# A change to a kernel

A Trainium2 kernel in raw Bass. Each change is traced through the code before it is run; then its result is given, and at the end why.

## The inputs

From the reference program:

~~~python
kernel_name = 'mk_gps_d1_gnn_r8_c30f04'
~~~

The reference program's inputs, by name, type and shape:

~~~text
x: float32 [1250, 512]
src: int32 [20000]
dst: int32 [20000]
L0_gnn_eps: float32 []
L0_gnn_W1: float32 [512, 1024]
L0_gnn_b1: float32 [1024]
L0_gnn_g1: float32 [1024]
L0_gnn_be1: float32 [1024]
L0_gnn_W2: float32 [1024, 512]
L0_gnn_b2: float32 [512]
L0_gnn_g2: float32 [512]
L0_gnn_be2: float32 [512]
L0_mix_Wq: float32 [512, 512]
L0_mix_bq: float32 [512]
L0_mix_Wk: float32 [512, 512]
L0_mix_bk: float32 [512]
L0_mix_Wv: float32 [512, 512]
L0_mix_bv: float32 [512]
L0_mix_Wp: float32 [512, 512]
L0_mix_bp: float32 [512]
L0_ffn_hash_proj: float32 [4, 512, 64]
L0_ffn_W1: float32 [64, 512, 256]
L0_ffn_W2: float32 [64, 256, 512]
~~~

## The kernel

This version passes the check below. Parts that the changes do not touch are left out, as marked.

~~~python
import concourse.bass as bass
from concourse import mybir
from contextlib import ExitStack
F32 = mybir.dt.float32
I32 = mybir.dt.int32
U32 = mybir.dt.uint32
BF16 = mybir.dt.bfloat16
F16 = mybir.dt.float16
F32R = mybir.dt.float32r
ALU = mybir.AluOpType
ACT = mybir.ActivationFunctionType
AX = mybir.AxisListType
N = 1250
NT = 10
D = 512
HID = 1024
NE = 20000
ET = 157
WIN = 28
WKEY = NT * WIN
ATW = N + WIN
OHG = 4
SPREAD = 15
BATCH = [(0, 1), (1, 3), (3, 6), (6, 10)]
NX, NY = 9, 6
CH = [(0, 418), (418, 416), (834, 416)]
NEXP = 64
CAP = 156
def rows(i):
    return min(128, N - 128 * i)
def edge_groups():
    out, t = [], 0
    while t < ET:
        m = 1
        while m < 4 and t + m < ET:
            a, b = 128 * t, min(128 * (t + m + 1), NE)
            if N * (b * b - a * a) > 20 * NE * NE:
                break
            m += 1
        out.append((t, m))
        t += m
    return out
GRP = edge_groups()
NG = len(GRP)
def front_schedule():
    due = []
    def at(t, *step):
        due.append((t, len(due), step))
# ... lines 49 to 63 left out
    for i in range(NT):
        k = begin + pair * i
        xt = k - (3.0 if i else 1.5)
        at(xt - 1.2, "xn", i)
        at(xt, "xt", i)
# ... lines 69 to 89 left out
    for c in range(3):
        base = first + 10 * turn * c
        for i in range(NT):
# ... lines 93 to 95 left out
            at(base + turn * i, "agg", c, i)
        zb = base + (3.5 if c else 2.5)
        at((first - 7, first - 3.5, first + 9)[c], "z", c)
        at((first - 6, first - 2.5, first + 10)[c], "zr", c)
# ... lines 100 to 125 left out
GROUPS = [(0, 4), (4, 8), (8, NT)]
ARGMAX = [(0, 6), (6, NT)]
STATS = [(0, 6), (6, NT)]
def route_order():
    order = [("lgp", i) for i in range(5)]
    for i in range(6):
        order += [("rt", i), ("lgt", i)] if i < 5 else [("lgp", i), ("lgt", i), ("rt", i)]
        order += [("lgc", i), ("xac", i), ("sta", i)]
    order += [("rv", 0), ("am", 0)]
    for i in (6, 7):
        order += [("rt", i), ("xac", i)]
    for i in range(6, NT):
        order += [("lgp", i), ("lgt", i), ("lgc", i)]
    order += [("rs", 0), ("sta", 6), ("sta", 7), ("am", 1)] + [("nrm", i) for i in range(4)]
    for i in (8, 9):
        order += [("rt", i), ("xac", i)]
    order += [("pick",), ("nrm", 4), ("nrm", 5), ("sta", 8), ("sta", 9), ("rv", 1), ("rs", 1)]
    return order + [("nrm", i) for i in range(6, NT)]
def bank_plan(order):
    filled, plan = [0] * 8, {}
    def fill(key, *banks):
        for b in banks:
            filled[b] += 1
        plan[key] = [(b, filled[b]) for b in banks]
    mix, nb = 0, 0
    for step in order:
        kind = step[0]
# ... lines 153 to 168 left out
        elif kind == "agg" and step[2] == NT - 1:
            fill(("agg", step[1]), *(range(4) if step[1] == 1 else range(4, 8)))
        elif kind == "zb":
            fill(step, *(range(4, 8) if step[1] == 1 else range(4)))
        elif kind in ("flag", "z"):
            fill(step, 6 if kind == "flag" else (4, 5, 0)[step[1]])
        elif kind == "kvt":
            fill(step, 0)
        elif kind in ("m", "p"):
# ... lines 178 to 184 left out
    for t in range(4):
        keys += [("h2", t, c) for c in range(3)]
        keys += [("xat", t - 1, g) for g in range(3)] if t else []
        keys += ["hpm"] if t == 1 else []
    keys += [("xat", 3, g) for g in range(3)]
    keys += [({"lgp": "lg", "rt": "rt"}[step[0]], step[1]) for step in route_order() if step[0] in ("lgp", "rt")]
    for key in keys:
        fill(key, nb % 8)
# ... lines 193 to 195 left out
        nb += 1
    for step in expert_order():
        r = step[1]
        fill(step, {"tr": 0, "up": 2, "down": 4, "hid": 6}[step[0]] + r % 2)
    return plan
def expert_order():
    order = [("tr", 0)]
    for r in range(32):
        order += [("tr", r + 1)] if r + 1 < 32 else []
        order.append(("up", r))
        order += [("down", r - 1)] if r >= 2 else []
        order.append(("hid", r))
        order += [("down", 0)] if r == 0 else []
    return order + [("down", 31)]
def gnn_mix_moe(nc, x_in, edg_in, chk_in, low_in, w1g, w2g, wqkvp, hp_in, vec_in, brow_in, cst_in, we_in, out):
    xn_d = nc.dram_tensor("xn_rows", [N, D], F32, kind="Internal").ap()
    xx_d = nc.dram_tensor("xx_rows", [N, D], F32, kind="Internal").ap()
    y_d = nc.dram_tensor("y_rows", [2 * N, D], F32, kind="Internal").ap()
    with ExitStack() as ctx:
        def sb(name, shape, dt=F32):
            return ctx.enter_context(nc.sbuf_tensor(name, shape, dt))
        def sem(name):
            return ctx.enter_context(nc.semaphore("s_" + name))
        mm, transpose = nc.tensor.matmul, nc.tensor.transpose
        V, A, G = nc.vector, nc.scalar, nc.gpsimd
        SPLIT, END = 20240, 44204
        cuts = [0, 5000, 10000, SPLIT, 27896, 32896, 36992, END]
        with ExitStack() as names:
            ROUND = [names.enter_context(nc.sbuf_tensor(f"ROUND_{q}", [128, cuts[q + 1] - cuts[q]], F32R))
                     for q in range(len(cuts) - 1)]
        BIG1 = sb("BIG1", [128, SPLIT])
        BIG2 = sb("BIG2", [128, END - SPLIT])
        def big(first, size):
            return BIG1[:, first:first + size] if first < SPLIT else BIG2[:, first - SPLIT:first - SPLIT + size]
        def rounded(first, size):
            q = max(k for k in range(len(ROUND)) if cuts[k] <= first)
            return ROUND[q][:, first - cuts[q]:first - cuts[q] + size]
        def by(ap, k):
            return ap.rearrange("p (k n) -> p k n", k=k)
        XA = sb("XA", [128, NT, D])
        CST = sb("CST", [128, 743])
        VEC = sb("VEC", [128, 45])
        XG4 = sb("XG4", [128, D])
        KSUM = sb("KSUM", [128, D])
        KVB = sb("KVB", [128, 4, 128])
        KSB = sb("KSB", [128, 4, 128])
        KS32 = sb("KS32", [128, 4, 32])
        EDG = sb("EDG", [128, 2, ET], I32)
        LOROW = sb("LOROW", [1, NG], I32)
        FLAG = sb("FLAG", [1, 4])
        FLAGI = sb("FLAGI", [1, 4], I32)
        EST = sb("EST", [128, 4])
        DC = sb("DC", [128, 2])
        IC = sb("IC", [128, 2], I32)
        ST = sb("ST", [128, NT, 6])
        MV = sb("MV", [128, NT, 2])
        RR = sb("RR", [128, NT])
        NM = sb("NM", [128, NT])
        RP1 = sb("RP1", [128, NT])
        BST = sb("BST", [128, 2, 3, 6])
        BMV = sb("BMV", [128, 2, 8])
        NBQ = sb("NBQ", [128, 4])
        BQ1 = sb("BQ1", [128, 4])
        OPE = sb("OPE", [128, 1])
        EPS = sb("EPS", [128, 1])
        TRIB = sb("TRIB", [128, 128], BF16)
        ONEB = sb("ONEB", [128, 128], BF16)
        TIDX = sb("TIDX", [128, 32], I32)
        SCIDX = sb("SCIDX", [128, 32], I32)
        PS = ctx.enter_context(nc.psum_tensor("PS", [128, 8, 512], F32))
        IDN = CST[:, 0:128]
        TRI = CST[:, 128:256]
        IOTA = CST[:, 256:544]
        BD = CST[:, 544:672]
        VAL = CST[:, 672:682]
        AID = CST[:, 682:702]
        ONE = CST[:, 742:743]
# ... lines 273 to 276 left out
        XT, HTL, HTH = by(big(XT0, 5000), 4), by(rounded(XT0, 5000), 4), by(rounded(XT0 + 5000, 5000), 4)
        HTHf = HTH.bitcast(F32)
        XN, XNL, XNH = by(big(XN0, 5120), NT), by(rounded(XN0, 5120), NT), by(rounded(XN0 + 5120, 5120), NT)
        XNHf, XNLf = XNH.bitcast(F32), XNL.bitcast(F32)
        AT16 = by(big(AT0, 6390).bitcast(F16), NT)
        ATR = [rounded(AT0 + 6400 + 418 * s, 418) for s in range(3)]
        QT = by(big(QT0, 5000), 4)
        QZL, QZH = by(rounded(QT0, 5000), 4), by(rounded(RW0, 5000), 4)
        QZHf = QZH.bitcast(F32)
        GTS = by(big(KK0, 2048), 4)
        TMP = by(big(TM0, 2048), 4)
        WV = by(big(TM0, 2048), 4)
        WK, WQ = by(big(RW0, 2048), 4), by(big(RW0 + 2048, 2048), 4)
        PHI = [TMP[:, 0, :], TMP[:, 2, :], big(KK0, 512), big(KK0 + 512, 512)]
        BK, BP = big(BR0, 512), KSB[:, :, :].rearrange("p r e -> p (r e)")
        KEYOH = big(XT0 + 5000, OHG * 2 * WKEY).bitcast(F16).rearrange("p (g m w) -> p g m w", g=OHG, m=4)
        SRCOH = big(XT0 + 7240, OHG * 256).bitcast(F16).rearrange("p (g m w) -> p g m w", g=OHG, m=4)
        KEYF, SMF, NSM = (big(XT0 + 8264 + ET * q, ET) for q in range(3))
        IOTA16 = big(XT0 + 8740, 144).bitcast(F16)
        DIF = by(big(XT0 + 8884, 512).bitcast(F16), 8)
        WP = by(big(OH0, 2048), 4)
        CHK = by(big(KK0, 2 * ET).bitcast(I32), 2)
        SELB = big(XT0 + 9868, 128)
        KBI, REL, ORD = (big(XT0 + 9396 + ET * q, ET) for q in range(3))
        FRWi = big(KK0 + 2 * ET, ET)[0:1, :].bitcast(I32)
        ZR = [XG4[:, 0:418], KVB[:, :, :].rearrange("p r e -> p (r e)")[:, 0:418], XG4[:, 0:418]]
        ML, MH = by(rounded(AT0, 2048), 4), by(rounded(AT0 + 2048, 2048), 4)
# ... lines 304 to 314 left out
        HP = by(big(XT0 + 5000, 1024), 4)
        ZERO = KVB[:, :, :].rearrange("p r e -> p (r e)")
        XNF = XN
        GXW = big(TM0, 512)
        OHW = big(TM0 + 512, 256)
        IOTAW = IOTA[:, 0:250]
        TM2 = by(big(40720, 2048), 4)
        RB = big(42768, 1152)
        XX = [TM2[:, 0, :], XG4[:, :], *(a[:, :, :].rearrange("p r e -> p (r e)") for a in (KSB, KVB))]
        RT = big(XT0, 4608)
        LG = big(41232, 2560).rearrange("p (a e) -> p a e", a=4 * NT)
        WIN1, WIN2 = (big(43792 + 160 * q, 160).rearrange("p (i a b) -> p i a b", i=NT, a=4) for q in range(2))
        IOTB, REV = big(44112, 32).bitcast(BF16), big(44144, 32).bitcast(BF16)
        AHL = big(44176, 20).bitcast(BF16)
        AHI, ALO = AHL[:, 0:20], AHL[:, 20:40]
        S1 = big(18312, 1928)
        off = [0]
        def scr(n):
            off[0] += n
            return S1[:, off[0] - n:off[0]]
        IOTAQ = scr(64).bitcast(F16)
        BEFORE = scr(16).rearrange("p (a b) -> p a b", a=4)
        SAME = scr(20)
        MX, IR, RANK = scr(40), scr(40), scr(40)
        PICK = scr(80).rearrange("p (i k h) -> p i k h", i=NT, k=2)
        REST = scr(20)
        SEL = scr(10).bitcast(BF16)
        SELI, ODDI = scr(20).bitcast(I32), scr(20).bitcast(I32)
        ODD, SIGN, BASE, PAIR = scr(20), scr(20), scr(20), scr(20)
        RAW, POSf, QS = scr(20), scr(20), scr(20)
        QP = scr(10).bitcast(F16)
        OHS = scr(320).bitcast(BF16).rearrange("p (i e) -> p i e", i=NT)
        EQB = scr(768).bitcast(BF16).rearrange("p (a e) -> p a e", e=NEXP)
        OHE = RT[:, 0:640].bitcast(BF16).rearrange("p (i k e) -> p i k e", i=NT, k=2)
        PRD = RT[:, 640:1920].rearrange("p (i k e) -> p i k e", i=NT, k=2)
        LQ = RT[:, 1920:3200].bitcast(BF16).rearrange("p (a q) -> p a q", a=20)
        RP, RPH, RPL = (RT[:, 3200 + 320 * q:3520 + 320 * q].bitcast(BF16).rearrange("p (a r) -> p a r", a=20)
                        for q in range(3))
        VIDX = RT[:, 4200:4264].rearrange("p (a r) -> p a r", a=2)
        RT5 = [RT[:, q:q + D] for q in range(0, 4608, D)]
        XG = [TM2[:, 0, :], TM2[:, 1, :], TM2[:, 2, :], XG4[:, :], *RT5[0:NX - 4]]
        HG = S1[:, 900:1412].rearrange("p (s d) -> p s d", s=2)
        HT = TM2[:, 3, :].rearrange("p (s d) -> p s d", s=2)
        XTT = [a[:, :, :].rearrange("p r e -> p (r e)") for a in (KSB, KVB)]
        YS = [RB[:, 0:512], RB[:, 512:1024], *RT5[NX - 4:NX + NY - 6]]
        YL = big(6024, 10240).rearrange("p (i a d) -> p i a d", i=NT, a=2)
        yv = y_d.rearrange("(t a) d -> t a d", a=2)
        ring = [big(q, 2048) for q in [6024, 16264, *range(8072, 14217, 2048), *range(20240, 38673, 2048)]]
        NR = len(ring)
        def slot(e):
            return e if e < NR else slot(2 * ((e - NR) // 2) + (e - NR) % 2)
        order = front_schedule()
        plan = bank_plan(order)
        ro = expert_order()
        def at_of(key):
            return plan[key][0]
        full = [sem(f"full{b}") for b in range(8)]
        moved = [sem(f"moved{b}") for b in range(8)]
        sd_row = [sem(f"d_row{i}") for i in range(NT)]
        sd_edg, sd_cst, sd_vec, sd_brow, sd_w1, sd_hp, sd_w2, sd_yz, sd_out = (
            sem("d_" + n) for n in ("edg", "cst", "vec", "brow", "w1", "hp", "w2", "yz", "out"))
        sd_w = {n: sem("d_w" + n) for n in "kvqp"}
        sd_xxs = [sem(f"d_xxs{q}") for q in range(4)]
        sd_we = [sem(f"d_we{q}") for q in range(NR)]
        sd_xg = [sem(f"d_xg{q}") for q in range(NX)]
        sd_ys = [sem(f"d_ys{q}") for q in range(NY)]
        (s_pool, s_key, s_dif, s_oh, s_soa, s_sod, s_koh, s_st, s_sq, s_rr, s_xn, s_xh, s_xl, s_res0, s_kr, s_ke,
         s_phi, s_ksum, s_g, s_ope, s_qr, s_qe, s_q, s_atr, s_agg, s_hth, s_htl, s_qz, s_qzl,
         s_kvt, s_mh) = (
            sem(n) for n in ("pool", "key", "dif", "oh", "soa", "sod", "koh", "st", "sq", "rr", "xn", "xh", "xl", "res0",
                             "kr", "ke", "phi", "ksum", "g", "ope", "qr", "qe", "q", "atr",
                             "agg", "hth", "htl", "qz", "qzl", "kvt", "mh"))
        (s_link, s_w1h, s_w1s, s_w2s, s_nv, s_ns, s_nb, s_relu, s_h1h, s_h1s, s_rv, s_rs, s_nrm, s_nrm2, s_sel, s_par, s_lgz, s_ohs, s_lq,
         s_tidx, s_res, s_most) = (
            sem(n) for n in ("link", "w1h", "w1s", "w2s", "nv", "ns", "nb", "relu", "h1h", "h1s", "rv", "rs", "nrm", "nrm2", "sel",
                             "par", "lgz", "ohs", "lq", "tidx", "res", "most"))
        fu = {n: sem("fu_" + n) for n in
              ("load", "idx", "w", "row", "xt", "xc", "up", "gelu", "down", "yc", "sc", "xg", "ys", "hid", "dve", "tab", "end")}
        ra = {n: sem("ra_" + n) for n in ("one", "sum", "end", "x", "t", "u", "s")}
        ra.update({n: fu[n] for n in ("idx", "row", "dve")})
        M2 = CAP - 64
        EX = big(20240, 2048)
        L2 = big(22288, 20 * M2).rearrange("p (a q) -> p a q", a=20)
        R2F = big(24336, 20 * NEXP).rearrange("p (a e) -> p a e", a=20)
        V2 = big(26384, NEXP)[0:M2, :]
        V3 = big(26448, NEXP)[0:M2, :]
        T2 = big(26512, NEXP)[0:M2, :].bitcast(I32)
        S2 = big(26576, NEXP)[0:M2, :].bitcast(I32)
        IT, IS = big(26640, 1)[0:M2, :].bitcast(I32), big(26641, 1)[0:M2, :].bitcast(I32)
        DSTC, SRCC = EDG[:, 1, :], EDG[:, 0, :]
        NKEY = {"key": 1, "bad": 2, "flag": 3}
        TILES = [0] + [t + m for t, m in GRP]
        SRC_ON_ACT = [g % 3 != 0 for g in range(NG)]
        def stored(sems, last, n):
            return [(sems[q % n], 16 * (q // n + 1)) for q in range(max(0, last - n + 1), last + 1)]
        def conv_free(j):
            if j % NT == NT - 1:
                b, use = plan["agg", j // NT][3]
                return full[b], use
            return s_agg, (j // NT) * (NT - 1) + j % NT + 1
        def end_of_experts(eng):
            eng.wait_ge(s_res, 1)
            b, use = at_of(("down", 31))
            eng.wait_ge(full[b], use)
            for sm, value in stored(sd_ys, 31, NY):
                eng.wait_ge(sm, value)
        def tensor(pe):
            def products(o, ah, al, bh, bl, first, last):
                mm(o, ah, bh, start=first, stop=False)
                mm(o, ah, bl, start=False, stop=False)
                return mm(o, al, bh, start=False, stop=last)
            def bank(key):
                b, use = at_of(key)
                if use > 1:
                    pe.wait_ge(moved[b], use - 1)
                return b, use
            for step in order:
# ... lines 432 to 475 left out
                elif kind == "atm":
                    g, (b, use) = step[1], bank(("at", step[1]))
                    t0, m = GRP[g]
                    if SRC_ON_ACT[g]:
                        pe.wait_ge(s_soa, sum(SRC_ON_ACT[:g + 1]))
                    else:
                        pe.wait_ge(s_sod, TILES[g + 1] - sum(GRP[q][1] for q in range(g) if SRC_ON_ACT[q]))
                    for q in range(m):
# ... lines 484 to 587 left out
            def rows_of_x(f):
                pe.wait_ge(s_res0, NT)
                for g, (a, e) in enumerate(GROUPS):
                    b, use = bank(("xat", f, g))
                    for i in range(a, e):
                        ins = transpose(PS[:, b, 128 * (i - a):128 * (i - a) + rows(i)], XA[0:rows(i), i, 128 * f:128 * f + 128],
                                        IDN[0:rows(i), 0:rows(i)])
                    ins.then_inc(full[b], 1)
# ... lines 596 to 620 left out
            for step in route_order():
                kind = step[0]
                if kind in ("lgp", "lgt"):
# ... lines 624 to 628 left out
                    b, use = at_of(("lg", i))
                    for t in range(3) if kind == "lgp" else (3,):
                        bx, ux = at_of(("xat", t, g))
                        pe.wait_ge(moved[bx], ux)
                        ins = mm(PS[0:n, b, 0:256], H2[:, t, 128 * i:128 * i + n], HP[:, t, :], start=(t == 0), stop=(t == 3))
                    if kind == "lgt":
                        ins.then_inc(full[b], 1)
                elif kind == "rt":
                    i, n, (b, use) = step[1], rows(step[1]), bank(step)
                    bx, ux = at_of(("xat", 3, i // 4))
# ... lines 639 to 659 left out
                mm(PS[:, b, 0:32], LQ[:, j, :], RPH[:, j, :], start=(j == 0), stop=False)
                ins = mm(PS[:, b, 0:32], LQ[:, j, :], RPL[:, j, :], start=False, stop=(j == 19))
            ins.then_inc(full[b], 1)
            b, use = at_of("most")
            pe.wait_ge(moved[b], use - 1)
            pe.wait_ge(s_most, 1)
            transpose(PS[0:1, b, 0:128], EST[:, 3:4], IDN).then_inc(full[b], 1)
            for step in ro:
                kind, r, (b, use) = step[0], step[1], at_of(step)
                s = r % 2
                pe.wait_ge(moved[b], use - 1)
                if kind == "tr":
                    pe.wait_ge(sd_xg[r % NX], 16 * (r // NX + 1))
                    for k in range(4):
                        ins = transpose(PS[:, b, 128 * k:128 * k + 128], XG[r % NX][:, 128 * k:128 * k + 128], IDN)
                elif kind == "up":
                    bt, ut = at_of(("tr", r))
                    pe.wait_ge(moved[bt], ut)
                    for j in range(2):
                        e = 2 * r + j
                        pe.wait_ge(sd_we[e % NR], 16 * (e // NR + 1))
                    for k in range(4):
                        for j in range(2):
                            buf = ring[slot(2 * r + j)]
                            ins = mm(PS[64 * j:64 * j + 64, b, 0:256], XTT[s][:, 128 * k + 64 * j:128 * k + 64 * j + 64],
                                     buf[:, 256 * k:256 * k + 256], start=(k == 0), stop=(k == 3))
                elif kind == "hid":
                    bu, uu = at_of(("up", r))
                    pe.wait_ge(moved[bu], uu)
                    for f2 in range(2):
                        ins = transpose(PS[:, b, 128 * f2:128 * f2 + 128], HG[:, s, 128 * f2:128 * f2 + 128], IDN)
                else:
                    bh, uh = at_of(("hid", r))
                    pe.wait_ge(moved[bh], uh)
                    for f2 in range(2):
                        for j in range(2):
                            buf = ring[slot(2 * r + j)]
                            ins = mm(PS[64 * j:64 * j + 64, b, :], HT[:, s, 128 * f2 + 64 * j:128 * f2 + 64 * j + 64],
                                     buf[:, 1024 + 512 * f2:1024 + 512 * f2 + 512], start=(f2 == 0), stop=(f2 == 1))
                ins.then_inc(full[b], 1)
            end_of_experts(pe)
            most = pe.value_load(FLAGI[0:1, 1:2], min_val=0, max_val=2 * N)
            with pe.If(most >= 64):
                full_pe(pe)
        def vector(dve):
            done = [0]
            def link(ins):
                done[0] += 1
                ins.then_inc(s_link, 1)
                dve.wait_ge(s_link, done[0])
            KBIi, SMIi = KBI.bitcast(I32), ORD.bitcast(I32)
            dve.wait_ge(sd_cst, 16)
            V.tensor_copy(IOTA16, IOTA).then_inc(s_oh, 1)
            dve.wait_ge(s_pool, 1)
            for step in order:
# ... lines 715 to 741 left out
                elif kind == "st":
                    i, n = step[1], rows(step[1])
                    dve.wait_ge(sd_row[i], 16)
                    link(V.bn_stats(ST[0:n, i, :], XA[0:n, i, :]))
                    V.bn_aggr(MV[0:n, i, :], ST[0:n, i, :]).then_inc(s_st, 1)
                elif kind == "rr":
# ... lines 748 to 789 left out
                elif kind == "ata":
# ... lines 791 to 794 left out
                    if g:
                        bp, up = at_of(("at", g - 1))
                        dve.wait_ge(moved[bp], up)
                    else:
                        dve.wait_ge(s_pool, 2)
                    dve.wait_ge(full[b], use)
# ... lines 801 to 809 left out
                elif kind == "xl":
                    i, n = step[1], rows(step[1])
                    dve.wait_ge(s_xh, i + 1)
                    if i < NT - 1:
                        dve.wait_ge(s_g, i + 1)
                    else:
                        b, use = plan["gts"][3]
                        dve.wait_ge(full[b], use)
# ... lines 818 to 880 left out
                elif kind == "pa":
                    i, n, (b, use) = step[1], rows(step[1]), at_of(("p", step[1]))
                    dve.wait_ge(full[b], use)
                    V.scalar_tensor_tensor(XA[0:n, i, :], XA[0:n, i, :], RP1[0:n, i:i + 1], PS[0:n, b, :], ALU.mult,
                                           ALU.add).then_inc(moved[b], 1)
                elif kind == "w1l":
# ... lines 887 to 889 left out
            def residual(i):
                n, (b, use) = rows(i), at_of(("p", i))
                dve.wait_ge(moved[b], use)
                V.scalar_tensor_tensor(XA[0:n, i, :], XA[0:n, i, :], NM[0:n, i:i + 1], BP[0:n, :], ALU.add,
                                       ALU.add).then_inc(s_res0, 1)
            def norm(t, s, m, key, buf, gam, bet):
# ... lines 896 to 908 left out
            for t in range(8):
# ... lines 910 to 917 left out
                V.tensor_tensor(W2L[:, t, :], W2[:, t, :], W2Hf[:, t, :], ALU.subtract).then_inc(s_w2s, 1)
                for q in ([t - 1] if t else []) + ([7] if t == 7 else []):
                    for c, (o, w) in enumerate(CH):
                        dve.wait_ge(s_h1h, 3 * q + c + 1)
                        ins = V.tensor_tensor(H1L[q][:, o:o + w], H1[q][:, o:o + w], H1Hf[q][:, o:o + w], ALU.subtract)
                    ins.then_inc(s_h1s, 1)
            def add_x(f):
                for g, (a, e) in enumerate(GROUPS):
                    o, w = 128 * a, min(128 * e, N) - 128 * a
                    b, use = at_of(("xat", f, g))
                    dve.wait_ge(full[b], use)
                    dve.wait_ge(s_relu, 9 + f if f < 3 else 12 + g)
                    V.tensor_tensor(H2[:, f, o:o + w], H2[:, f, o:o + w], PS[:, b, 0:w], ALU.add).then_inc(moved[b], 1)
            V.tensor_copy(TRIB[:, :], TRI).then_inc(s_ohs, 1)
# ... lines 932 to 952 left out
            def pick():
# ... lines 954 to 968 left out
                dve.wait_ge(s_sel, 1)
                b, use = at_of(("rt", NT - 1))
                dve.wait_ge(full[b], use)
                link(V.tensor_tensor(OHE, IOTB.unsqueeze(1).unsqueeze(1).broadcast_to([128, NT, 2, NEXP]),
                                     SEL.rearrange("p (i k) -> p i k", i=NT).unsqueeze(3).broadcast_to([128, NT, 2, NEXP]),
                                     ALU.is_equal))
                V.tensor_tensor(OHS, OHE[:, :, 0, :], OHE[:, :, 1, :], ALU.add).then_inc(s_ohs, 1)
# ... lines 976 to 986 left out
            for step in route_order():
                kind = step[0]
                if kind == "am":
# ... lines 990 to 992 left out
                    dve.wait_ge(moved[b], use)
                    wide = [128, 4 * (e - a), NEXP]
                    link(V.tensor_reduce(MX[:, m].unsqueeze(2), LG[:, m, :], AX.X, ALU.max))
                    eq = EQB[:, 0:4 * (e - a), :]
# ... lines 997 to 999 left out
                elif kind == "sta":
                    i, n, (b, use) = step[1], rows(step[1]), at_of(("rt", step[1]))
                    dve.wait_ge(moved[b], use)
                    link(V.bn_stats(ST[0:n, i, :], XA[0:n, i, :]))
                    V.bn_aggr(MV[0:n, i, :], ST[0:n, i, :]).then_inc(s_st, 1)
                elif kind == "rv":
# ... lines 1006 to 1015 left out
            for q, (i, e) in enumerate(((0, 8), (8, NT))):
                b, use = at_of(f"below{q}")
                before = PS[:, b, 0:64 * (e - i)].rearrange("p (i e) -> p i e", e=NEXP).unsqueeze(2).broadcast_to(
                    [128, e - i, 2, NEXP])
                dve.wait_ge(full[b], use)
                V.tensor_tensor(PRD[:, i:e, :, :], OHE[:, i:e, :, :], before, ALU.mult).then_inc(moved[b], 1)
# ... lines 1022 to 1043 left out
            for step in ro:
                kind, r, (b, use) = step[0], step[1], at_of(step)
                if kind == "hid":
                    dve.wait_ge(full[b], use)
                    if r >= 2:
                        bd, ud = at_of(("down", r - 2))
                        dve.wait_ge(full[bd], ud)
                    V.tensor_copy(HT[:, r % 2, :], PS[:, b, 0:256]).then_inc(moved[b], 1)
                elif kind == "down":
                    dve.wait_ge(full[b], use)
                    if r >= NY:
                        dve.wait_ge(sd_ys[r % NY], 16 * (r // NY))
                    V.tensor_copy(YS[r % NY], PS[:, b, :]).then_inc(moved[b], 1)
            end_of_experts(dve)
            most = dve.value_load(FLAGI[0:1, 1:2], min_val=0, max_val=2 * N)
            with dve.If(most >= 64):
                full_dve(dve)
            for i in range(NT):
                n = rows(i)
                dve.wait_ge(sd_row[i], 32)
                link(V.tensor_tensor(YL[0:n, i, 0, :], YL[0:n, i, 0, :], YL[0:n, i, 1, :], ALU.add))
                V.scalar_tensor_tensor(YL[0:n, i, 0, :], YL[0:n, i, 0, :], 0.5, XA[0:n, i, :], ALU.mult,
                                       ALU.add).then_inc(s_res, 1)
        def scalar(act):
            act.dma_start(CST[:, :], cst_in[:, 0:743]).then_inc(sd_cst, 16)
            act.dma_start(WK, wqkvp[0].rearrange("(k p) n -> p k n", p=128)).then_inc(sd_w["k"], 16)
            act.dma_start(VEC[:, :], vec_in[:, :]).then_inc(sd_vec, 16)
            act.dma_start(BK, brow_in[:, 0:512]).then_inc(sd_brow, 16)
            act.dma_start(BP, brow_in[:, 512:1024]).then_inc(sd_brow, 16)
            act.dma_start(SELB, cst_in[:, 743:871]).then_inc(sd_brow, 16)
            act.dma_start(WQ, wqkvp[2].rearrange("(k p) n -> p k n", p=128)).then_inc(sd_w["q"], 16)
            act.dma_start(WP, wqkvp[3].rearrange("(k p) n -> p k n", p=128)).then_inc(sd_w["p"], 16)
            for step in order:
                kind = step[0]
                if kind == "sq":
                    q = slice(*BATCH[step[1]])
                    act.wait_ge(s_st, BATCH[step[1]][1])
                    if step[1] == 0:
                        act.wait_ge(s_pool, 2)
                    A.activation(RR[:, q], MV[:, q, 1], ACT.Sqrt, bias=EPS[:, 0:1]).then_inc(s_sq, 1)
                elif kind == "xn":
                    i, n = step[1], rows(step[1])
                    act.wait_ge(s_rr, 1 + sum(i >= b for _, b in BATCH[:-1]))
                    A.activation(XN[0:n, i, :], XA[0:n, i, :], ACT.Identity, bias=NM[0:n, i:i + 1],
                                 scale=RR[0:n, i:i + 1]).then_inc(s_xn, 1)
                elif kind == "xtc":
# ... lines 1090 to 1131 left out
                elif kind == "qact":
# ... lines 1133 to 1136 left out
                    if m < 2:
                        act.wait_ge(s_phi, NT)
                        act.wait_ge(s_ope, 3)
                    else:
                        act.wait_ge(s_q, m - 1)
                    act.wait_ge(full[b], use)
# ... lines 1143 to 1174 left out
            def norm(t, m, buf):
                act.wait_ge(s_nv, t + 1)
                A.activation(m[:, 3:4], m[:, 2:3], ACT.Sqrt).then_inc(s_ns, 1)
                act.wait_ge(s_nb, t + 1)
                for a, e in GROUPS if t == 11 else [(0, NT)]:
                    part = buf[:, 128 * a:min(128 * e, N)]
                    A.activation(part, part, ACT.Relu, bias=m[:, 7:8], scale=m[:, 5:6]).then_inc(s_relu, 1)
            for t in range(8):
# ... lines 1183 to 1186 left out
                norm(t, BMV[:, t % 2, :], H1[t])
                for q in ([t - 1] if t else []) + ([7] if t == 7 else []):
                    act.wait_ge(s_relu, q + 1)
                    if q >= 5:
# ... lines 1191 to 1200 left out
            for step in route_order():
# ... lines 1202 to 1208 left out
                elif kind == "xac":
                    i, n, (b, use) = step[1], rows(step[1]), at_of(("rt", step[1]))
                    act.wait_ge(full[b], use)
                    A.copy(XA[0:n, i, :], PS[0:n, b, :]).then_inc(moved[b], 1)
                elif kind == "rs":
                    a, e = STATS[step[1]]
                    act.wait_ge(s_rv, step[1] + 1)
                    A.activation(RR[:, a:e], RR[:, a:e], ACT.Sqrt).then_inc(s_rs, 1)
                elif kind == "nrm":
# ... lines 1218 to 1221 left out
                    if i >= 4:
                        act.wait_ge(sd_xxs[i % 4], 16 * (i // 4))
                    A.activation(XX[i % 4][0:n, :], XA[0:n, i, :], ACT.Identity, bias=NM[0:n, i:i + 1],
                                 scale=RR[0:n, i:i + 1]).then_inc(s_nrm2, 1)
                    act.wait_ge(s_nrm2, i + 1)
                    act.dma_start(xx_d[128 * i:128 * i + n, :], XX[i % 4][0:n, :]).then_inc(sd_xxs[i % 4], 16)
            for step in ro:
                kind, r, (b, use) = step[0], step[1], at_of(step)
                s = r % 2
                if kind == "tr":
                    act.wait_ge(full[b], use)
                    if r >= 2:
                        bu, uu = at_of(("up", r - 2))
                        act.wait_ge(full[bu], uu)
                    A.copy(XTT[s][:, :], PS[:, b, :]).then_inc(moved[b], 1)
                elif kind == "up":
                    act.wait_ge(full[b], use)
                    if r >= 2:
# ... lines 1240 to 1254 left out
        def gpsimd(pool):
# ... lines 1256 to 1260 left out
            for step in order:
                kind = step[0]
                if kind == "phi":
# ... lines 1264 to 1266 left out
                    if i == 0:
                        G.tensor_copy(KSUM[:, :], u).then_inc(s_ksum, 1)
                    else:
                        pool.wait_ge(s_ksum, i)
                        G.tensor_tensor(KSUM[0:n, :], KSUM[0:n, :], u, ALU.add).then_inc(s_ksum, 1)
# ... lines 1272 to 1280 left out
            def gather_pair(r):
                G.indirect_dma_start(out=XG[r % NX], out_offset=None, in_=xx_d[:, :],
                                     in_offset=bass.IndirectOffsetOnAxis(ap=TIDX[:, r:r + 1], axis=0),
                                     bounds_check=N - 1, oob_is_err=False).then_inc(sd_xg[r % NX], 16)
            def scatter_pair(r):
                b, use = at_of(("down", r))
                pool.wait_ge(moved[b], use)
                G.indirect_dma_start(out=y_d[:, :], out_offset=bass.IndirectOffsetOnAxis(ap=SCIDX[:, r:r + 1], axis=0),
                                     in_=YS[r % NY], in_offset=None, bounds_check=2 * N - 1,
                                     oob_is_err=False).then_inc(sd_ys[r % NY], 16)
            step = [0]
            def chain(ins):
                step[0] += 1
                ins.then_inc(s_par, 1)
                pool.wait_ge(s_par, step[0])
# ... lines 1296 to 1309 left out
                gather_pair(r)
            b, use = at_of("slots")
            pool.wait_ge(moved[b], use)
            pool.wait_ge(sd_yz, 16 * 20)
            for r in range(32):
                if r + NX < 32:
                    b, use = at_of(("tr", r))
                    pool.wait_ge(full[b], use)
                    gather_pair(r + NX)
                if r != 1:
                    scatter_pair(max(r - 1, 0))
            scatter_pair(31)
            end_of_experts(pool)
            most = pool.value_load(FLAGI[0:1, 1:2], min_val=0, max_val=2 * N)
            with pool.If(most >= 64):
                full_pool(pool)
        def sync(sp):
            def load_expert(e):
                sp.dma_start(ring[slot(e)], we_in[e]).then_inc(sd_we[e % NR], 16)
            sp.dma_start(EDG[:, :, :], edg_in.rearrange("p (a t) -> p a t", a=2)).then_inc(sd_edg, 16)
            sp.dma_start(CHK[:, 0:2, :], chk_in.rearrange("p (a t) -> p a t", a=2)).then_inc(sd_edg, 16)
            for i in range(NT):
                n = rows(i)
                sp.dma_start(XA[0:n, i, :], x_in[128 * i:128 * i + n, :]).then_inc(sd_row[i], 16)
                if i == 2:
                    sp.dma_start(LOROW[:, :], low_in[:, 0:NG]).then_inc(sd_edg, 16)
                    sp.dma_start(FRWi, low_in[:, NG:NG + ET]).then_inc(sd_edg, 16)
            sp.wait_ge(s_q, 12)
            sp.dma_start(WV, wqkvp[1].rearrange("(k p) n -> p k n", p=128)).then_inc(sd_w["v"], 16)
            sp.wait_ge(s_key, NKEY["flag"])
            for b, use in plan["agg", 2]:
                sp.wait_ge(full[b], use)
            far = sp.value_load(FLAGI[0:1, 0:1], min_val=0, max_val=2000)
            with sp.If(far >= WIN):
                wide_sp(sp)
            sp.dma_start(big(XN0, 4096), w1g[:, :]).then_inc(sd_w1, 16)
            b, use = at_of(("kvt",))
            sp.wait_ge(full[b], use)
            sp.dma_start(W2, w2g.rearrange("(k p) n -> p k n", p=128)).then_inc(sd_w2, 16)
            sp.wait_ge(s_pool, 5)
            for i in range(20):
                n = min(128, 2 * N - 128 * i)
                sp.dma_start(y_d[128 * i:128 * i + n, :], ZERO[0:n, :]).then_inc(sd_yz, 16)
            b, use = at_of(("h1", 7, 2))
            sp.wait_ge(full[b], use)
            sp.dma_start(HP, hp_in.rearrange("(k p) n -> p k n", p=128)).then_inc(sd_hp, 16)
            load_expert(0)
            load_expert(1)
            b, use = at_of(("h2", 3, 2))
            sp.wait_ge(full[b], use)
            for e in range(2, NR):
                load_expert(e)
            for r in range(32):
                b, use = at_of(("down", r))
                for e in (NR + 2 * r, NR + 2 * r + 1):
                    if e < NEXP:
                        sp.wait_ge(full[b], use)
                        load_expert(e)
            end_of_experts(sp)
            most = sp.value_load(FLAGI[0:1, 1:2], min_val=0, max_val=2 * N)
            with sp.If(most >= 64):
                full_sp(sp)
            for i in range(NT):
                n = rows(i)
                sp.dma_start(YL[0:n, i, :, :], yv[128 * i:128 * i + n, :, :]).then_inc(sd_row[i], 16)
        def wide_dve(eng):
            n = [0]
            def link(ins):
                n[0] += 1
                ins.then_inc(ra["dve"], 1)
                eng.wait_ge(ra["dve"], n[0])
            for i in range(NT):
                m = rows(i)
                V.tensor_tensor(XNF[0:m, i, :], XNLf[0:m, i, :], XNHf[0:m, i, :], ALU.add).then_inc(ra["x"], 1)
            for i in range(NT):
                m = rows(i)
# ... lines 1386 to 1407 left out
        def wide_sp(eng):
            for i in range(NT):
                m = rows(i)
                eng.wait_ge(ra["x"], i + 1)
                eng.dma_start(xn_d[128 * i:128 * i + m, :], XNF[0:m, i, :]).then_inc(ra["s"], 16)
            eng.wait_ge(ra["s"], 16 * NT)
            eng.wait_ge(ra["end"], 1)
        def wide_pool(eng):
            eng.wait_ge(ra["s"], 16 * NT)
            with eng.Fori(0, ET):
                eng.wait_ge(ra["idx"], 1)
                eng.sem_clear(ra["idx"])
                G.indirect_dma_start(out=GXW, out_offset=None, in_=xn_d[:, :],
                                     in_offset=bass.IndirectOffsetOnAxis(ap=IC[:, 0:1], axis=0)).then_inc(fu["xg"], 16)
                eng.drain().then_inc(ra["row"], 1)
        def wide_pe(eng):
# ... lines 1424 to 1444 left out
        def take(eng, name, value):
            eng.wait_ge(fu[name], value)
            eng.sem_clear(fu[name])
        def full_dve(eng):
            n = [0]
            def link(ins):
                n[0] += 1
                ins.then_inc(fu["dve"], 1)
                eng.wait_ge(fu["dve"], n[0])
            link(V.tensor_scalar(QS, POSf, -64.0, None, ALU.add))
            link(V.tensor_tensor(L2, IOTA[:, 0:M2].unsqueeze(1).broadcast_to([128, 20, M2]),
                                 QS.unsqueeze(2).broadcast_to([128, 20, M2]), ALU.is_equal))
            link(V.tensor_tensor(R2F, IOTA[:, 0:NEXP].unsqueeze(1).broadcast_to([128, 20, NEXP]),
                                 SEL.unsqueeze(2).broadcast_to([128, 20, NEXP]), ALU.is_equal))
            link(V.tensor_tensor(R2F, R2F, AID.unsqueeze(2).broadcast_to([128, 20, NEXP]), ALU.mult))
            V.memset(DC[:, 0:1], 0.0).then_inc(fu["tab"], 1)
            take(eng, "up", 1)
            link(V.tensor_copy(V2, PS[0:M2, 0, 0:NEXP]))
            link(V.tensor_scalar(V3, V2, 1.0, -1.0, ALU.max, ALU.add))
            link(V.tensor_copy(T2, V3))
# ... lines 1465 to 1468 left out
            eng.sem_clear(fu["dve"])
            with eng.Fori(0, NEXP) as e:
                n[0] = 0
                link(V.tensor_copy(IT, T2[:, bass.ds(e, 1)]))
# ... lines 1473 to 1477 left out
                V.tensor_copy(XTT[0][:, :].rearrange("p (k n) -> p k n", k=4)[:, :, 0:M2],
                              PS[:, 0, :].rearrange("p (k n) -> p k n", k=4)[:, :, 0:M2]).then_inc(fu["xc"], 1)
                take(eng, "down", 1)
                V.tensor_copy(YS[0][0:M2, :], PS[0:M2, 4, :]).then_inc(fu["yc"], 1)
                take(eng, "sc", 1)
            V.memset(DC[:, 1:2], 0.0).then_inc(fu["end"], 1)
        def full_pool(eng):
            with eng.Fori(0, NEXP):
                take(eng, "idx", 1)
                G.indirect_dma_start(out=XG[0][0:M2, :], out_offset=None, in_=xx_d[:, :],
                                     in_offset=bass.IndirectOffsetOnAxis(ap=IT, axis=0)).then_inc(fu["xg"], 16)
                eng.drain().then_inc(fu["row"], 1)
                take(eng, "yc", 1)
                G.indirect_dma_start(out=y_d[:, :], out_offset=bass.IndirectOffsetOnAxis(ap=IS, axis=0),
                                     in_=YS[0][0:M2, :], in_offset=None, bounds_check=2 * N - 1,
                                     oob_is_err=False).then_inc(fu["ys"], 16)
                eng.drain().then_inc(fu["sc"], 1)
        def full_sp(eng):
            with eng.Fori(0, NEXP) as e:
                take(eng, "load", 1)
                eng.dma_start(EX[:, :], we_in[bass.ds(e, 1), :, :].rearrange("a p n -> (a p) n")).then_inc(fu["w"], 16)
            take(eng, "end", 1)
        def full_act(eng):
            with eng.Fori(0, NEXP):
                take(eng, "gelu", 1)
                A.activation(HT[:, 0, 0:2 * M2], PS[:, 2, 0:2 * M2], ACT.Gelu).then_inc(fu["hid"], 1)
        def full_pe(eng):
            take(eng, "tab", 1)
            for j in range(20):
                last = mm(PS[0:M2, 0, 0:NEXP], L2[:, j, :], R2F[:, j, :], start=(j == 0), stop=(j == 19))
            last.then_inc(fu["up"], 1)
            with eng.Fori(0, NEXP):
                take(eng, "row", 1)
                for k in range(4):
# ... lines 1512 to 1522 left out
                for f2 in range(2):
                    last = mm(PS[0:M2, 4, :], HT[:, 0, M2 * f2:M2 * f2 + M2],
                              EX[:, 1024 + 512 * f2:1024 + 512 * f2 + 512], start=(f2 == 0), stop=(f2 == 1))
                last.then_inc(fu["down"], 1)
        block = ctx.enter_context(nc.Block())
        block.sync(lambda eng: sync(eng))
# ... lines 1529 to 1549 left out
def kernel(**inputs):
# ... lines 1551 to 1555 left out
    def tiles(a):
        return a.reshape(ET, 128).T
# ... lines 1558 to 1567 left out
    def cols(a):
        return a.reshape(-1, 128).T
# ... lines 1570 to 1587 left out
    for name, a in arrays.items():
        a = np.ascontiguousarray(a)
        ins[f"in_{name}"] = a
        args.append(nc.dram_tensor(f"in_{name}", a.shape, _mybir.dt.from_np(a.dtype), kind="ExternalInput").ap())
    out = nc.dram_tensor("out_0", (N, D), _mybir.dt.float32, kind="ExternalOutput").ap()
# ... lines 1593 to 1596 left out
~~~

## The check

Each version is built for the chip and then run in the instruction-level simulator with its race detector on. The run must end, and the outputs must be finite and agree with the reference within bounds. A version can fail by a data race, a semaphore race, a deadlock, NaN or inf, wrong values, a read of memory that it has not written, or a refusal by the build. The simulator fills memory that was never written with NaN and refuses most reads of bytes that still belong to an earlier tile. The race detector takes semaphore waits and drains, with what follows from them, as order. Queue order serves between TensorE's matmuls and transposes, except in the row-tile case below; on another engine it does not order a compute instruction's write after an earlier compute instruction's read, whatever the distance. It also counts as data races, when nothing orders them, two engines on one PSUM bank and 32-partition quadrant, reads included; two matmuls from different row tiles of one tiling mode into one bank and quadrant; and two Pool instructions in which different Q7 cores both read or both write the same 16 partitions, the cores being counted from each operand's start partition. A wait on an engine's compute instruction covers its earlier compute instructions. Most reads of SBUF or PSUM bytes last written under another tensor's name are refused, padding included.

## Change 1, to the kernel above

~~~diff
--- before.py
+++ after.py
@@ -211,6 +211,7 @@
     xn_d = nc.dram_tensor("xn_rows", [N, D], F32, kind="Internal").ap()
     xx_d = nc.dram_tensor("xx_rows", [N, D], F32, kind="Internal").ap()
     y_d = nc.dram_tensor("y_rows", [2 * N, D], F32, kind="Internal").ap()
+    xa_d = nc.dram_tensor("xa_rows", [8 * 128, D], F32, kind="Internal").ap()
     with ExitStack() as ctx:
         def sb(name, shape, dt=F32):
             return ctx.enter_context(nc.sbuf_tensor(name, shape, dt))
@@ -360,7 +361,10 @@
         YL = big(6024, 10240).rearrange("p (i a d) -> p i a d", i=NT, a=2)
         yv = y_d.rearrange("(t a) d -> t a d", a=2)
         ring = [big(q, 2048) for q in [6024, 16264, *range(8072, 14217, 2048), *range(20240, 38673, 2048)]]
+        ring += [XA[:, 4 * q:4 * q + 4, :].rearrange("p i d -> p (i d)") for q in range(2)]
         NR = len(ring)
+        NPR = NR // 2
+        HALVED = [NPR, 31]
         def slot(e):
             return e if e < NR else slot(2 * ((e - NR) // 2) + (e - NR) % 2)
         order = front_schedule()
@@ -375,7 +379,8 @@
             sem("d_" + n) for n in ("edg", "cst", "vec", "brow", "w1", "hp", "w2", "yz", "out"))
         sd_w = {n: sem("d_w" + n) for n in "kvqp"}
         sd_xxs = [sem(f"d_xxs{q}") for q in range(4)]
-        sd_we = [sem(f"d_we{q}") for q in range(NR)]
+        sd_we = [sem(f"d_we{q}") for q in range(NPR)]
+        sd_half, sd_xas, sd_xal = sem("d_half"), sem("d_xas"), sem("d_xal")
         sd_xg = [sem(f"d_xg{q}") for q in range(NX)]
         sd_ys = [sem(f"d_ys{q}") for q in range(NY)]
         (s_pool, s_key, s_dif, s_oh, s_soa, s_sod, s_koh, s_st, s_sq, s_rr, s_xn, s_xh, s_xl, s_res0, s_kr, s_ke,
@@ -675,9 +680,10 @@
                 elif kind == "up":
                     bt, ut = at_of(("tr", r))
                     pe.wait_ge(moved[bt], ut)
-                    for j in range(2):
-                        e = 2 * r + j
-                        pe.wait_ge(sd_we[e % NR], 16 * (e // NR + 1))
+                    if r in HALVED:
+                        pe.wait_ge(sd_half, 32 * (HALVED.index(r) + 1))
+                    else:
+                        pe.wait_ge(sd_we[r % NPR], 32 * (r // NPR + 1))
                     for k in range(4):
                         for j in range(2):
                             buf = ring[slot(2 * r + j)]
@@ -691,6 +697,8 @@
                 else:
                     bh, uh = at_of(("hid", r))
                     pe.wait_ge(moved[bh], uh)
+                    if r in HALVED:
+                        pe.wait_ge(sd_we[r % NPR], 32 * (r // NPR + 1))
                     for f2 in range(2):
                         for j in range(2):
                             buf = ring[slot(2 * r + j)]
@@ -1061,6 +1069,7 @@
             for i in range(NT):
                 n = rows(i)
                 dve.wait_ge(sd_row[i], 32)
+                dve.wait_ge(sd_xal, 32)
                 link(V.tensor_tensor(YL[0:n, i, 0, :], YL[0:n, i, 0, :], YL[0:n, i, 1, :], ALU.add))
                 V.scalar_tensor_tensor(YL[0:n, i, 0, :], YL[0:n, i, 0, :], 0.5, XA[0:n, i, :], ALU.mult,
                                        ALU.add).then_inc(s_res, 1)
@@ -1325,7 +1334,10 @@
                 full_pool(pool)
         def sync(sp):
             def load_expert(e):
-                sp.dma_start(ring[slot(e)], we_in[e]).then_inc(sd_we[e % NR], 16)
+                sp.dma_start(ring[slot(e)], we_in[e]).then_inc(sd_we[e // 2 % NPR], 16)
+            def load_half(e, h):
+                sp.dma_start(ring[slot(e)][:, 1024 * h:1024 * h + 1024],
+                             we_in[e][:, 1024 * h:1024 * h + 1024]).then_inc(sd_we[e // 2 % NPR] if h else sd_half, 16)
             sp.dma_start(EDG[:, :, :], edg_in.rearrange("p (a t) -> p a t", a=2)).then_inc(sd_edg, 16)
             sp.dma_start(CHK[:, 0:2, :], chk_in.rearrange("p (a t) -> p a t", a=2)).then_inc(sd_edg, 16)
             for i in range(NT):
@@ -1357,14 +1369,34 @@
             load_expert(1)
             b, use = at_of(("h2", 3, 2))
             sp.wait_ge(full[b], use)
-            for e in range(2, NR):
+            for e in range(2, NR - 2):
                 load_expert(e)
-            for r in range(32):
-                b, use = at_of(("down", r))
-                for e in (NR + 2 * r, NR + 2 * r + 1):
-                    if e < NEXP:
-                        sp.wait_ge(full[b], use)
-                        load_expert(e)
+            for i in range(8):
+                b, use = at_of(("rt", i))
+                sp.wait_ge(moved[b], use)
+                sp.dma_start(xa_d[128 * i:128 * i + 128, :], XA[:, i, :]).then_inc(sd_xas, 16)
+            sp.wait_ge(sd_xas, 16 * 8)
+            sp.wait_ge(s_nrm2, 8)
+            load_expert(NR - 2)
+            load_expert(NR - 1)
+            for r in range(NPR, 32):
+                if r == NPR:
+                    b, use = at_of(("up", 0))
+                    sp.wait_ge(full[b], use)
+                    load_half(2 * r, 0)
+                    load_half(2 * r + 1, 0)
+                b, use = at_of(("down", r - NPR))
+                sp.wait_ge(full[b], use)
+                if r in HALVED:
+                    for h in range(0 if r > NPR else 1, 2):
+                        load_half(2 * r, h)
+                        load_half(2 * r + 1, h)
+                else:
+                    load_expert(2 * r)
+                    load_expert(2 * r + 1)
+            for q in range(2):
+                sp.dma_start(XA[:, 4 * q:4 * q + 4, :],
+                             xa_d[512 * q:512 * q + 512, :].rearrange("(i p) d -> p i d", p=128)).then_inc(sd_xal, 16)
             end_of_experts(sp)
             most = sp.value_load(FLAGI[0:1, 1:2], min_val=0, max_val=2 * N)
             with sp.If(most >= 64):
~~~

### Trace

1. The diff, hunk by hunk.
 - `xa_d`: a new internal DRAM tensor [1024, 512].
 - `ring += [XA[:, 4 * q:4 * q + 4, :]...]`: two more weight buffers, over XA tiles 0-3 and 4-7. `NPR = NR // 2` and `HALVED = [NPR, 31]` are added.
 - `sd_we` becomes one semaphore per pair position; `sd_half`, `sd_xas`, `sd_xal` are new.
 - PE "up": waits on `sd_half` or `sd_we[r % NPR]`. PE "down": an extra wait for halved pairs.
 - DVE tail: `dve.wait_ge(sd_xal, 32)`.
 - SP: `load_expert` uses the new semaphore and `load_half` is added. Tiles 0-7 of XA are spilled, and the reload loop is rewritten. XA is restored before `end_of_experts(sp)`.

2. Ring numbers. The old list has 6024, 16264, four entries from 8072 to 14216 and ten from 20240 to 38672, so 16. With two more, NR = 18, NPR = 9 and HALVED = [9, 31]. `slot(e)` for e >= 18 recurses to `slot(e - 18)`, since `2*((e-NR)//2)+(e-NR)%2` equals e - 18. Pair r therefore uses slots 2(r % 9) and 2(r % 9) + 1. Slots 16 and 17, the XA ones, belong to pairs 8, 17 and 26. Each XA view is 4 × 512 = 2048 contiguous F32 columns, the size of the other slots. DMA may write it and TensorE may read it, and both use the name XA.

3. Do the semaphore counts match? Pair 0 puts 16 + 16 on `sd_we[0]`, and up(0) waits 32. Pair 9 is halved: h=0 puts 32 on `sd_half` and up(9) waits 32*(0+1) = 32; h=1 brings `sd_we[0]` to 64 and down(9) waits 32*(1+1) = 64. Pair 17 uses `sd_we[8]`, total 64, wait 64. Pair 31 brings `sd_half` to 64 (wait 64) and `sd_we[4]` to 128 after pairs 4, 13 and 22 (wait 128). Two DMAs share one semaphore, but each wait asks for the full sum. The Trainium skill's DMA page warns about a count filled by a later DMA. Here the next 32 on a semaphore is issued only after down of the preceding pair, whose own wait has already passed. The second use of `sd_half` follows down(22), which is after up(9). Closed.

4. Does the early half load of pair 9 hit a reader? `load_half(18, 0)` writes columns 0-1023 of slot 0 after full of up(0). That up reads `buf[:, 256 * k:256 * k + 256]` for k up to 3, so exactly columns 0-1023. Down(0) reads from column 1024 on, and those columns are written after `full` of down(0). For r = 9, `range(1, 2)` gives only h=1; for r = 31, `range(0, 2)` gives both, after down(22), the previous owner of slots 8 and 9. Closed.

5. The spill. For i = 0..7 SP waits `moved[b]` of ("rt", i), which `A.copy(XA[0:n, i, :], ...)` increments. rows(i) = 128 for i <= 7, so each store reads written bytes only. `sp.wait_ge(sd_xas, 16 * 8)` covers all eight stores, hence the XA reads too. Closed.

6. Are other XA readers done before pair 8 is loaded? `sp.wait_ge(s_nrm2, 8)` covers nrm 0-7 on ACT. In `route_order` the step ("rv", 1) comes after sta 0-9, "rs" waits on `s_rv`, and nrm 6 and 7 stand after rs 1 in the ACT queue. So the bn_stats reads are behind that wait as well. The first lines of "nrm" are left out, but they cannot weaken the ACT completion count. TensorE's transposes of XA in `rows_of_x` precede the XA overwrite of the existing flow. Closed.

7. Can SP hang here? Its waits on rt, on nrm and then on up(0) and down(0) depend on PE and ACT work whose only SP inputs in the expert phase are pairs 0-7, loaded earlier. Up(8) needs pair 8, which is issued before the loop's first wait. Reload r waits down(r - 9), which needs only pairs up to r - 9. No cycle.

8. The loop over r = 9..31 by hand. r = 9 waits down(0); r = 17 waits down(8), then loads experts 34 and 35 into slots 16 and 17 (XA), correct because down(8) read them last. r = 26 waits down(17) and loads experts 52 and 53 into XA again. r = 31 waits down(22) and issues the halves of pair 31. That is the last wait in the loop.

9. The restore. Immediately after the loop SP issues `sp.dma_start(XA[:, 4 * q:4 * q + 4, :], xa_d[...])` for q = 0 and 1. Which event frees XA? Its last weight tenants are experts 52 and 53, pair 26. Up(26) reads columns 0-1023 of each and down(26) the rest. Does any line make SP wait for down(26)? The last wait was `full` of down(22). `end_of_experts(sp)`, which waits for down(31), comes after the restore rather than before it.

10. Could order follow indirectly? Down banks are 4 + r % 2. Down(22) and down(26) share bank 4, yet the wait value is that of down(22), two uses earlier. Down(22) in PE queue order stands before up(24), since `expert_order` places down(r-1) after up(r), giving up(23), down(22), hid(23). So up(26) and down(26) are still to come. Their only data gates are `sd_we[8] >= 96`, moved values and the gathers; none of them involves the restore. The restore writes are thus unordered with those matmul reads.

11. There is a second collision. The loads of experts 52 and 53 were issued by SP after down(17) and SP never waits on `sd_we[8]`. Their writes to XA and the restore's writes are two DMAs to the same bytes. The Trainium skill's DMA page says that DMAs through one engine or queue are not ordered in completion, only by a semaphore wait. Even if the load has landed by then, the reads of step 10 remain exposed.

12. The tail. `dve.wait_ge(sd_xal, 32)` matches two restores of 16, and the DVE final add reads XA after it. The read-back of `xa_d` is ordered by `sd_xas >= 128`. Semaphores: 16 `sd_we` became 9 plus 3 new, so fewer in all. Tiles 8 and 9 of XA are never overwritten. Nothing more here.

13. Weighing. Counts, halves, spill and first XA loads close. The restore into XA after down(22), while pair 26 still owns slots 16 and 17, does not close on any schedule, since no semaphore links it to up(26) or down(26). Overwritten weights would also bring wrong values, but the unordered accesses are met first by the race detector. The forecast is a data race on XA.

Verdict before the run: it fails with a data race (chance of passing: 3 in 100).

### Result

The version failed with a data race.

~~~text
RaceCondition: Single-core race (core 0)
WRITE(XA) without proper synchronization with prior op WRITE(XA) that updates s_d_we8 to 80, but this WRITE only waited on s_d_we8 >= 64. Both are SDMA packets (numbered per (queue, engine) ring, over the whole run, in the order their producers registered them): prior is packets on HWDGE queue of SP (qSPDynamicHW) engines 0,1,2,3,4,5,6,7,8,9,10,11,12,13,14,15 (#100 on engine 0); current is packets on HWDGE queue of SP (qSPDynamicHW) engines 0,1,2,3,4,5,6,7,8,9,10,11,12,13,14,15 (#114 on engine 0): same ring (engine 0), but no packet from #100 up to (not including) #114 carries DMB or WB, and a [cut]
Prior Instruction I-226 :  SP DMACopy wait:S[s_full5]>=25 out=[dt.float32@XA_set:[[5120, 128], [1, 2048]]] in=[dt.float32@in_we_set+13631488:[[2048, 128], [1, 2048]]] queue=qSPDynamicHW mode=Copy oob_is_err=True cce_op=AluOpType.bypass single_packet=False ant_dge_precooked=True  update:S[s_d_we8]+=16
Current Instruction I-245 :  SP DMACopy out=[dt.float32@XA_set:[[5120, 128], [512, 4], [1, 512]]] in=[dt.float32@xa_rows_set:[[512, 128], [65536, 4], [1, 512]]] queue=qSPDynamicHW mode=Copy oob_is_err=True cce_op=AluOpType.bypass single_packet=False ant_dge_precooked=True  update:S[s_d_xal]+=16
~~~

## Trying a fix

Steps 9 to 11 name it: I-226 loads expert 52 (13631488 = 52 × 262144) into XA, and I-245, the restore, knows only `s_d_we8 >= 64`, pair 17's total. The message is cut. SP must wait for down(26), behind PE's wait for 96, before restoring.

~~~diff
--- before.py
+++ after.py
@@ -1395,4 +1395,6 @@
                     load_expert(2 * r)
                     load_expert(2 * r + 1)
+            b, use = at_of(("down", 3 * NPR - 1))
+            sp.wait_ge(full[b], use)
             for q in range(2):
                 sp.dma_start(XA[:, 4 * q:4 * q + 4, :],
~~~

With NPR = 9 the new wait names down(26). Its increment follows up(26) in PE order, and up(26) waited for `sd_we[8] >= 96`, so both loads and every matmul read of XA precede the restore. All reloads are issued before this wait, so no cycle arises. Both restores write disjoint tiles. What remains is a fault that the first race hid, perhaps in a left-out reader of XA; the printed readers all close. Chance of passing: 88 in 100.

The patched version passed the check.

The pass confirms that the race on XA is gone and that no later one stood behind it; the patched version was not run on a chip. The patch cures the fault, since `full` of down(26) follows the last reads of the borrowed slots. It gives up the restore's overlap with the work from down(22) to down(26), but keeps the rest of the change. No other printed place shows the same slip.

## Why change 1 failed

The deciding rule is in the Trainium skill's DMA page: one ring does not order two DMAs' writes, and the wait for the full completion count does. Before the change no DMA wrote XA after the first loads, and the loads into `YL`, over ring slots, stood behind `end_of_experts(sp)`. A chip could be harmed: weights of pair 26 overwritten, or late weights left in the restored XA.

The trace in hindsight. The forecast was right, and steps 8 to 11 decided it. Step 11 found the pair of writes that the message reports. Step 13 rests its finding on the PE reads instead, a real exposure that the message does not show.

One step is false. Step 7 says down(r - 9) "needs only pairs up to r - 9". For r = 10 to 31, `expert_order` puts down(r - 9) behind up(r - 8) in PE's queue, so pair r - 8 is needed. That pair is issued earlier, so the absence of a cycle stands. Step 6 rests partly on the left-out "rv" and "nrm" lines; the pass of the patched version supports its closing in the simulator.

To carry over. When a ring of DMA weight buffers borrows a tensor and a later DMA restores it, find the last pair that occupies the borrowed slots and check that the restore is ordered, directly or through other waits, after that pair's loads have completed and after its last reader, since the loop's final wait may belong to an earlier pair.
